# A change to a kernel

A Trainium2 kernel in raw Bass. Each change is traced through the code before it is run; then its result is given, and at the end why.

## The inputs

From the reference program:

~~~python
kernel_name = 'mk_seq_preln_d1_jaxref_r8_0cb931'
~~~

The reference program's inputs, by name, type and shape:

~~~text
L0_attn_x: float32 [4, 512, 128]
L0_attn_W_B: float32 [128, 128]
L0_attn_b_B: float32 [128]
L0_attn_W_C: float32 [128, 128]
L0_attn_b_C: float32 [128]
L0_attn_W_dt1: float32 [128, 32]
L0_attn_b_dt1: float32 [32]
L0_attn_W_dt2: float32 [32, 128]
L0_attn_b_dt2: float32 [128]
L0_attn_omega_base: float32 [128]
L0_attn_D: float32 [128]
L0_attn_W_out: float32 [128, 128]
L0_attn_b_out: float32 [128]
L0_ffn_Wr: float32 [8, 128]
L0_ffn_W1: float32 [8, 512, 128]
L0_ffn_W2: float32 [8, 128, 512]
L0_ffn_W3: float32 [8, 512, 128]
~~~

## The kernel

This version passes the check below. Parts that the changes do not touch are left out, as marked.

~~~python
from contextlib import ExitStack
import math
import numpy as np
import concourse.bass as bass
from concourse import mybir
P = 128
F32 = mybir.dt.float32
F32R = mybir.dt.float32r
BF16 = mybir.dt.bfloat16
I32 = mybir.dt.int32
U32 = mybir.dt.uint32
ALU = mybir.AluOpType
ACT = mybir.ActivationFunctionType
AX = mybir.AxisListType
BATCH, SEQ, DIM = 4, 512, 128
TOKENS = BATCH * SEQ
NT = TOKENS // P
TB = SEQ // P
EXPERTS, FF = 8, 512
NE = EXPERTS - 1
KF = FF // P
TILES = (TOKENS + NE * (P - 1)) // P
REGION = NT
TAIL = TILES - TOKENS // P
SORTED = NE * REGION + TAIL
ROW = DIM + 2
TOKENS_OFF = 2 * TOKENS
EPS = 1e-5
SET_LN_EXP, SET_SILU_SIN = 6, 18
MAGIC = 1.5 * 2.0 ** 23
ZROWS = 2
TWO_PI = 6.283185
def build(nc, x, vecs, b_dt1, rows, w_b, w_c, w_dt1t, w_dt2, w_out, w_rt, w_ff, out, scratch):
    with ExitStack() as ctx:
        def sb(name, shape, dt=F32):
            return ctx.enter_context(nc.sbuf_tensor(name, shape, dt))
        def sem(name):
            return ctx.enter_context(nc.semaphore(name))
        bank = [ctx.enter_context(nc.psum_tensor(f"bank{i}", [P, 512], F32)) for i in range(8)]
# ... lines 40 to 43 left out
        w_e0 = sb("w_e0", [P, 3 * FF])
        stage = sb("stage", [P, 2, 3 * FF])
        vec = sb("vec", [P, 4])
        turn = sb("turn", [P, 1])
        RANKS_AT = TB * EXPERTS
        half_pi = sb("half_pi", [P, 1])
        row = sb("row", [P, 2, DIM])
        ident = sb("ident", [P, P])
        tri = sb("tri", [P, P], BF16)
        ones_bf = sb("ones_bf", [P, P], BF16)
# ... lines 54 to 62 left out
        xnT = sb("xnT", [P, TOKENS])
        one = sb("one", [P, SEQ])
        x2 = xt
        xn2 = sb("xn2", [P, TB, DIM])
        xn2T = xn[:].rearrange("p j d -> p (j d)")
        xn2S = sb("xn2S", [P, SEQ])
        pay = sb("pay", [P, NT, ROW])
        sil = sb("sil", [P, 2, FF])
        hT0 = sb("hT0", [P, KF, SEQ])
        y0 = xnT[:].rearrange("p (j d) -> p j d", d=DIM)
        ex = sb("ex", [P, NT, EXPERTS + 1])
        eq, pos3 = sb("eq", [P, TB, NE]), sb("pos3", [P, TB, NE])
        oh = sb("oh", [P, NT, NE], BF16)
        seen = sb("seen", [P, NE], BF16)
        seen_b = sb("seen_b", [P, NE])
        mx8, mx7, mn = sb("mx8", [P, TB]), sb("mx7", [P, TB]), sb("mn", [P, TB])
        zs, pr, gs = sb("zs", [P, TB]), sb("pr", [P, TB, 2]), sb("gs", [P, TB])
        g0 = sb("g0", [P, NT])
        eidx = sb("eidx", [P, TB, NE])
        starts, magic_starts = sb("starts", [P, NE]), sb("magic_starts", [P, NE])
# ... lines 83 to 91 left out
        SPLIT = 2 * 3 * FF
        HELD = 5
        with ExitStack() as early:
            def eb(name, shape, dt=F32):
                return early.enter_context(nc.sbuf_tensor(name, shape, dt))
            eb("held", [P, HELD * SPLIT])
            r_pos = eb("r_pos", [P, TOKENS])
            r_log = eb("r_log", [P, TOKENS])
            r_abs, cum, kph, tph = (eb(n, [P, SEQ]) for n in ("r_abs", "cum", "kph", "tph"))
            names = ("nf", "naf", "sn", "cs", "cc", "csn", "mr", "mi", "ret")
            nf, naf, sn, cs, cc, csn, mr, mi, ret = (eb(n, [P, SEQ]) for n in names)
            cont = eb("cont", [P, TOKENS])
            CmT = eb("CmT", [P, TOKENS])
        wx = sb("wx", [P, NE, 2, 3 * FF], F32R)
        xs = sb("xs", [P, 2, ROW])
        xh, xl = sb("xh", [P, 2, P], F32R), sb("xl", [P, 2, P], F32R)
        hN = sb("hN", [P, 2, FF])
        hh, hl = sb("hh", [P, 2, FF], F32R), sb("hl", [P, 2, FF], F32R)
        ys = sb("ys", [P, TILES * DIM])
        s_xb = [sem(f"s_x{b}") for b in range(BATCH)]
        s_w, s_v, s_e0, s_zero, w_hi, w_lo = (sem(n) for n in ("s_w", "s_v", "s_e0", "s_zero", "w_hi", "w_lo"))
        s_st = [sem("s_st0"), sem("s_st1")]
        c_ones, c_id, c_pool, c_dve = sem("c_ones"), sem("c_id"), sem("c_pool"), sem("c_dve")
        zeros_set, seen_set, tok_set = sem("zeros_set"), sem("seen_set"), sem("tok_set")
        wdt_mm, wdt_sb, bdt_sb = sem("wdt_mm"), sem("wdt_sb"), sem("bdt_sb")
        ln1_var, ln1_rstd, dstep = sem("ln1_var"), sem("ln1_rstd"), sem("dstep")
        xn_ready, xn_T, xnT_ready = sem("xn_ready"), sem("xn_T"), sem("xnT_ready")
        dt_mm, b_mm, c_mm = sem("dt_mm"), sem("b_mm"), sem("c_mm")
        pos_done, abs_done, exp_done, log_done = sem("pos_done"), sem("abs_done"), sem("exp_done"), sem("log_done")
        cont_done, cm_done, pstep, base_done = sem("cont_done"), sem("cm_done"), sem("pstep"), sem("base_done")
        nf_done, naf_done, sin_done, cos_done = sem("nf_done"), sem("naf_done"), sem("sin_done"), sem("cos_done")
        ret_done, y_mm, x2_done = sem("ret_done"), sem("y_mm"), sem("x2_done")
        ln2_var, ln2_rstd, xn2_done = sem("ln2_var"), sem("ln2_rstd"), sem("xn2_done")
        xn2S_ready = sem("xn2S_ready")
        xn2_T, xn2T_ready, pay_done, lg_mm = sem("xn2_T"), sem("xn2T_ready"), sem("pay_done"), sem("lg_mm")
        h_mm, sil_done, h_done, y0_mm, y0_done = sem("h_mm"), sem("sil_done"), sem("h_done"), sem("y0_mm"), sem("y0_done")
        rt_exp, oh_done, seen_done, rank_mm, rank_read, pos_ready = (
            sem(n) for n in ("rt_exp", "oh_done", "seen_done", "rank_mm", "rank_read", "pos_ready"))
        experts_ready, places_ready = sem("experts_ready"), sem("places_ready")
        z_ready, pay_gate, s_sort = sem("z_ready"), sem("pay_gate"), sem("s_sort")
        base_out, s_base = sem("base_out"), sem("s_base")
        s_xs = [sem("s_xs0"), sem("s_xs1")]
        xs_T, xh_ready, xl_ready, hh_ready, dgate, dh1_mm, dh_mm, dsil, dh, dh_T, hl_ready, dy_mm, dy, dtok = (
            sem(n) for n in ("xs_T", "xh_ready", "xl_ready", "hh_ready", "dgate", "dh1_mm", "dh_mm", "dsil", "dh", "dh_T", "hl_ready", "dy_mm", "dy", "dtok"))
        s_out = sem("s_out")
        def batch(t, b):
            return t[:, bass.ds(b * SEQ, SEQ)]
        def tiles(t, b):
            return t[:, bass.ds(b * TB, TB), :]
        def hold(eng):
            eng.wait_ge(c_id, 1)
        scr_tiles = scratch.rearrange("(t p) c -> t p c", p=P)
        block = ctx.enter_context(nc.Block())
        @block.sync
        def _(sp):
            for b in range(BATCH):
                sp.dma_start(xt[:, b * TB:(b + 1) * TB, :],
                             x[b * SEQ:(b + 1) * SEQ, :].rearrange("(j p) d -> p j d", p=P)).then_inc(s_xb[b], 16)
            sp.dma_start(row[:], rows.partition_broadcast(P)).then_inc(s_v, 16)
            sp.wait_ge(s_w, 16 * 8)
            sp.dma_start(w_e0[:], w_ff[:, 0:3 * FF]).then_inc(s_e0, 16)
            def load_expert(e):
                sp.dma_start(stage[:, (e - 1) % 2, :], w_ff[:, e * 3 * FF:(e + 1) * 3 * FF]).then_inc(s_st[(e - 1) % 2], 16)
            load_expert(1)
            load_expert(2)
            sp.wait_ge(zeros_set, 1)
            sp.dma_start(scratch.rearrange("(p t c) d -> p t (c d)", p=P, c=ZROWS),
                         zrow[:].rearrange("p (o c) -> p o c", o=1).to_broadcast([P, SORTED // ZROWS, ZROWS * ROW])).then_inc(s_zero, 16)
            for e in range(3, EXPERTS):
                sp.wait_ge(w_lo, e - 2)
                load_expert(e)
            sp.wait_ge(base_out, BATCH)
            sp.dma_start(out.rearrange("(j p) d -> p j d", p=P), y0).then_inc(s_base, 16)
            def load_tile(t, q):
                place = sp.value_load(place_of[0:1, bass.ds(t, 1)], min_val=0, max_val=SORTED - 1)
                sp.dma_start(xs[:, q, :], scr_tiles[bass.ds(place, 1)].rearrange("o p c -> (o p) c")).then_inc(s_xs[q], 16)
            sp.wait_ge(places_ready, 1)
            sp.wait_ge(s_sort, 16 * NT)
            for t in range(2):
                load_tile(t, t)
            with sp.Fori(1, TILES // 2) as i:
                for q in range(2):
                    t = 2 * i + q
                    sp.wait_ge(xs_T, t - 1)
                    sp.wait_ge(dgate, t - 1)
                    sp.wait_ge(dtok, t - 1)
                    load_tile(t, q)
        @block.gpsimd
        def _(pool):
            pool.memset(ident[:], 0.0).then_inc(c_ones, 1)
            pool.memset(ones_bf[:], 1.0).then_inc(c_ones, 1)
            pool.memset(minus_half[:], -0.5).then_inc(c_ones, 1)
            pool.memset(one[:], 1.0).then_inc(c_ones, 1)
            pool.wait_ge(c_ones, 4)
            pool.affine_select(out=ident[:], in_=ident[:], compare_op=ALU.not_equal, fill=1.0, base=0,
                               pattern=[[-1, P]], channel_multiplier=1).then_inc(c_id, 1)
            pool.affine_select(out=tri[:], in_=ones_bf[:], compare_op=ALU.is_ge, fill=0.0, base=-1,
# ... lines 189 to 208 left out
            with pool.Fori(0, BATCH // 2) as i:
                for q in range(2):
                    b = 2 * i + q
                    pool.tensor_tensor(xnD[:, q, :, :], tiles(xn, b), row[:, 0:1, :].to_broadcast([P, TB, DIM]), ALU.mult).then_inc(pstep, 1)
                    flat = tiles(xt, b)
                    pool.tensor_tensor(flat, flat, row[:, 1:2, :].to_broadcast([P, TB, DIM]), ALU.add).then_inc(pstep, 1)
                    pool.wait_ge(pstep, 2 * b + 2)
                    pool.tensor_tensor(spare[:], minus_half[:, 0:1], minus_half[:, 0:1], ALU.mult)
                    pool.tensor_tensor(flat, flat, xnD[:, q, :, :], ALU.add).then_inc(base_done, 1)
            def low_parts(e):
                pool.wait_ge(w_hi, e)
                pool.tensor_tensor(wx[:, e - 1, 1, :], stage[:, (e - 1) % 2, :],
                                   wx[:, e - 1, 0, :].bitcast(F32), ALU.subtract).then_inc(w_lo, 1)
            def sort_rows(b):
                pool.wait_ge(pay_gate, b + 1)
                pool.wait_ge(pay_done, b + 1)
                pool.wait_ge(pos_ready, b + 1)
                for j in range(b * TB, (b + 1) * TB):
                    pool.indirect_dma_start(scratch, bass.IndirectOffsetOnAxis(pos_i[:, j:j + 1], 0),
                                            pay[:, j, :], None).then_inc(s_sort, 16)
            low_parts(1)
            for b, experts in enumerate(((2, 3), (4,), (5,), (6,))):
                pool.wait_ge(ln2_var, b + 1)
                pool.tensor_tensor(rstd[:, 0:TB], vpe[:, 0:TB], minus_half[:, 0:TB], ALU.pow).then_inc(ln2_rstd, 1)
                if b == 1:
                    pool.wait_ge(tok_set, 1)
                    pool.wait_ge(s_zero, 16)
                if b:
                    sort_rows(b - 1)
                for e in experts:
                    low_parts(e)
            sort_rows(BATCH - 1)
            low_parts(7)
            pool.wait_ge(s_base, 16)
            for t in range(TILES):
                pool.wait_ge(dtok, t + 1)
                pool.wait_ge(dy, t + 1)
                pool.indirect_dma_start(out, bass.IndirectOffsetOnAxis(ytok[:, t:t + 1], 0),
                                        ys[:, t * DIM:(t + 1) * DIM], None, bounds_check=TOKENS - 1,
                                        oob_is_err=False, compute_op=ALU.add).then_inc(s_out, 16)
            pool.wait_ge(s_out, 16 * TILES)
        @block.scalar
        def _(act):
# ... lines 252 to 254 left out
            def load_table(which):
                act.add_instruction(mybir.InstLoadActFuncSet(
                    name=nc.get_next_instruction_name(), act_func_set_id=which, ins=[], outs=[]))
            load_table(SET_LN_EXP)
            act.wait_ge(wdt_mm, 1)
            act.activation(wdt[:], bank[1][:, 0:DIM], ACT.Copy).then_inc(wdt_sb, 1)
            def keep_turned(b, q):
                hold(act)
                act.wait_ge(xn_T, b + 1)
                act.activation(batch(xnT, b), bank[4 * q][:], ACT.Copy).then_inc(xnT_ready, 1)
            def softplus_and_c(b):
                act.wait_ge(dt_mm, b + 1)
# ... lines 267 to 285 left out
            load_table(SET_SILU_SIN)
            def phase(b, first=False):
                act.wait_ge(nf_done, b + 1)
                if not first:
                    act.wait_ge(ret_done, b)
                act.activation(naf[:], nf[:], ACT.Abs).then_inc(naf_done, 1)
                act.activation(sn[:], nf[:], ACT.Sin, scale=-TWO_PI).then_inc(sin_done, 1)
                act.wait_ge(naf_done, b + 1)
                act.activation(cs[:], naf[:], ACT.Sin, scale=-TWO_PI, bias=half_pi[:, 0:1]).then_inc(cos_done, 1)
            def high_parts(e):
                q = (e - 1) % 2
                act.wait_ge(s_st[q], 16 * ((e + 1) // 2))
                act.activation(wx[:, e - 1, 0, :], stage[:, q, :], ACT.Copy).then_inc(w_hi, 1)
            def keep_norm(b, first=False):
                hold(act)
                act.wait_ge(xn2_done, b + 1)
                act.activation(tiles(pay, b)[:, :, 0:DIM], xn2[:], ACT.Copy).then_inc(pay_done, 1)
                hold(act)
                act.wait_ge(xn2_T, b + 1)
                act.activation(batch(xn2T, b), bank[5][:], ACT.Copy).then_inc(xn2T_ready, 1)
                if not first:
                    act.wait_ge(lg_mm, b)
                act.activation(xn2S[:], bank[5][:], ACT.Copy).then_inc(xn2S_ready, 1)
            def silu0(b, k, first=False):
                act.wait_ge(h_mm, KF * b + k + 1)
                if not first or k >= 2:
                    act.wait_ge(h_done, KF * b + k - 1)
                act.activation(sil[:, k % 2, :], bank[2 * (k % 2)][:], ACT.Silu).then_inc(sil_done, 1)
            def keep_y0(b):
                hold(act)
                act.wait_ge(y0_mm, b + 1)
                act.activation(tiles(y0, b), bank[7][:].rearrange("p (j d) -> p j d", j=TB), ACT.Copy).then_inc(y0_done, 1)
            def exponentials(b):
                load_table(SET_LN_EXP)
                act.wait_ge(z_ready, b + 1)
                act.activation(tiles(ex, b), tiles(ex, b), ACT.Exp).then_inc(rt_exp, 1)
                load_table(SET_SILU_SIN)
            act.wait_ge(c_pool, 2)
            phase(0, True)
            high_parts(1)
            phase(1)
            high_parts(2)
            keep_norm(0, True)
            exponentials(0)
            high_parts(3)
            for b in range(1, BATCH):
                if b + 1 < BATCH:
                    phase(b + 1)
                silu0(b - 1, 0, b == 1)
                silu0(b - 1, 1, b == 1)
                keep_norm(b)
                silu0(b - 1, 2, b == 1)
                silu0(b - 1, 3, b == 1)
                exponentials(b)
                keep_y0(b - 1)
                high_parts(b + 3)
            for k in range(KF):
                silu0(BATCH - 1, k)
            keep_y0(BATCH - 1)
            high_parts(7)
            def turn_x(t, q, i, first=False):
                hold(act)
                act.wait_ge(xs_T, t + 1)
                act.wait_ge(s_xs[q], 16 * (i + 1))
                if not first:
                    act.wait_ge(dh_mm, t - 1)
                act.activation(xh[:, q, :], bank[5][:, 0:P], ACT.Copy).then_inc(xh_ready, 1)
                act.activation(gt[:, bass.ds(t, 1)], xs[:, q, DIM:DIM + 1], ACT.Copy).then_inc(dgate, 1)
            def high_h(t, q, first=False):
                act.wait_ge(dh_T, t + 1)
                if not first:
                    act.wait_ge(dy_mm, t - 1)
                act.activation(hh[:, q, :], bank[4 + 2 * q][:], ACT.Copy).then_inc(hh_ready, 1)
            def silu(t, q, first=False):
                act.wait_ge(dh1_mm, t + 1)
                if not first:
                    act.wait_ge(dh, t - 1)
                act.activation(sil[:, q, :], bank[2 * q][:], ACT.Silu).then_inc(dsil, 1)
            def keep_y(t, q):
                hold(act)
                act.wait_ge(dy_mm, t + 1)
                act.wait_ge(dgate, t + 1)
                act.activation(ys[:, bass.ds(t * DIM, DIM)], bank[7][:, 0:DIM], ACT.Copy,
                               scale=gt[:, bass.ds(t, 1)]).then_inc(dy, 1)
            turn_x(0, 0, 0, True)
# ... lines 371 to 394 left out
        def _(pe):
            mm = pe.matmul
            pe.wait_ge(s_w, 16 * 8)
            mm(bank[1][:, 0:DIM], wd1t[:], wd2[:], start=True, stop=True)
            mm(bank[1][:, DIM:DIM + 1], wd2[:], bd1[:], start=True, stop=True).then_inc(wdt_mm, 1)
            pe.wait_ge(c_id, 1)
            pe.wait_ge(wdt_sb, 1)
            pe.wait_ge(bdt_sb, 1)
            def turn(b, first=False):
                pe.wait_ge(xn_ready, b + 1)
                if not first:
                    pe.wait_ge(xnT_ready, b - 1)
                for j in range(TB):
                    last = pe.transpose(bank[4 * (b % 2)][:, j * P:(j + 1) * P], xn[:, b * TB + j, :], ident[:])
                last.then_inc(xn_T, 1)
            def project(b, first=False):
                pe.wait_ge(xnT_ready, b + 1)
                if not first:
                    pe.wait_ge(abs_done, b)
                    pe.wait_ge(pos_done, b)
                mm(bank[1][:], wdt[:], batch(xnT, b), start=True, stop=True).then_inc(dt_mm, 1)
                if not first:
                    pe.wait_ge(cont_done, b)
                mm(bank[2][:], wB[:], batch(xnT, b), start=True, stop=True).then_inc(b_mm, 1)
                if not first:
                    pe.wait_ge(cm_done, b)
                mm(bank[3][:], wC[:], batch(xnT, b), start=True, stop=True).then_inc(c_mm, 1)
            for b in range(BATCH):
                turn(b, b < 2)
                if b:
                    project(b - 1, b == 1)
            project(BATCH - 1)
            def out_proj(b, first=False):
                pe.wait_ge(ret_done, b + 1)
                if not first:
                    pe.wait_ge(x2_done, b)
                for j in range(TB):
                    last = mm(bank[4][:, j * DIM:(j + 1) * DIM], ret[:, j * P:(j + 1) * P], wO[:], start=True, stop=True)
                last.then_inc(y_mm, 1)
            def turn2(b, first=False):
                pe.wait_ge(xn2_done, b + 1)
                if not first:
                    pe.wait_ge(xn2S_ready, b)
                for j in range(TB):
                    last = pe.transpose(bank[5][:, j * P:(j + 1) * P], xn2[:, j, :], ident[:])
                last.then_inc(xn2_T, 1)
            def logits(b, first=False):
                pe.wait_ge(xn2S_ready, b + 1)
                if not first:
                    pe.wait_ge(z_ready, b)
                    pe.wait_ge(rank_read, b)
                for j in range(TB):
                    last = mm(bank[6][:, j * EXPERTS:(j + 1) * EXPERTS], xn2S[:, j * P:(j + 1) * P], wR[:], start=True, stop=True)
                last.then_inc(lg_mm, 1)
            def hidden0(b, k, first=False):
                if not first or k >= 2:
                    pe.wait_ge(h_done, KF * b + k - 1)
                pair = 2 * (k % 2)
                mm(bank[pair][:], w_e0[:, k * P:(k + 1) * P], batch(xn2T, b), start=True, stop=True)
                mm(bank[pair + 1][:], w_e0[:, FF + k * P:FF + (k + 1) * P], batch(xn2T, b), start=True, stop=True).then_inc(h_mm, 1)
            def down0(b, first=False):
                pe.wait_ge(h_done, KF * (b + 1))
                if not first:
                    pe.wait_ge(y0_done, b)
                for j in range(TB):
                    for k in range(KF):
                        last = mm(bank[7][:, j * DIM:(j + 1) * DIM], hT0[:, k, j * P:(j + 1) * P],
                                  w_e0[:, 2 * FF + k * DIM:2 * FF + (k + 1) * DIM], start=(k == 0), stop=(k == KF - 1))
                last.then_inc(y0_mm, 1)
            def ranks(b):
                pe.wait_ge(oh_done, b + 1)
                pe.wait_ge(z_ready, b + 1)
                if b:
                    pe.wait_ge(seen_done, b)
                else:
                    pe.wait_ge(seen_set, 1)
                at = RANKS_AT
                past = seen[:].rearrange("p (o e) -> p o e", o=1).to_broadcast([P, TB, NE])
                mm(bank[6][:, at:at + TB * NE], tri[:], tiles(oh, b), start=True, stop=False)
                mm(bank[6][:, at:at + TB * NE], ones_bf[:], past, start=False, stop=False)
                for j in range(TB - 1):
                    after = oh[:, b * TB + j:b * TB + j + 1, :].to_broadcast([P, TB - 1 - j, NE])
                    last = mm(bank[6][:, at + (j + 1) * NE:at + TB * NE], ones_bf[:], after, start=False, stop=(j == TB - 2))
                if b == BATCH - 1:
                    at += TB * NE
                    mm(bank[6][:, at:at + NE], ones_bf[:], seen[:], start=True, stop=False)
                    for j in range(TB):
                        last = mm(bank[6][:, at:at + NE], ones_bf[:], oh[:, b * TB + j, :], start=False, stop=(j == TB - 1))
                last.then_inc(rank_mm, 1)
            out_proj(0, True)
            turn2(0, True)
            logits(0, True)
            pe.wait_ge(s_e0, 16)
            pe.wait_ge(pos_done, BATCH)
            pe.wait_ge(cont_done, BATCH)
            pe.wait_ge(cm_done, BATCH)
            for b in range(1, BATCH):
                out_proj(b)
                hidden0(b - 1, 0, b == 1)
                ranks(b - 1)
                hidden0(b - 1, 1, b == 1)
                turn2(b)
                hidden0(b - 1, 2, b == 1)
                logits(b)
                hidden0(b - 1, 3, b == 1)
                down0(b - 1, b == 1)
            hidden0(BATCH - 1, 0)
            ranks(BATCH - 1)
            hidden0(BATCH - 1, 1)
            hidden0(BATCH - 1, 2)
            hidden0(BATCH - 1, 3)
            down0(BATCH - 1)
            def turn_x(t, q, i, first=False):
                pe.wait_ge(s_xs[q], 16 * (i + 1))
                if not first:
                    pe.wait_ge(xl_ready, t)
                pe.transpose(bank[5][:, 0:P], xs[:, q, 0:DIM], ident[:]).then_inc(xs_T, 1)
            PARTS = ((0, 0), (1, 0), (0, 1))
            def weights(e, part, at, n):
                return wx[:, bass.ds(e, 1), part, at:at + n].rearrange("p o n -> p (o n)")
            def up(bk, m, e, t, q):
                for n, (low, part) in enumerate(PARTS):
                    last = mm(bank[bk][:], (xh, xl)[low][:, q, :], weights(e, part, m * FF, FF), start=(n == 0), stop=(n == 2))
                return last
            def expert(t):
                return pe.value_load(expert_of[0:1, bass.ds(t, 1)], min_val=0, max_val=NE - 1)
            def turn_h(t, q, first=False):
                pe.wait_ge(dh, t + 1)
                if not first:
                    pe.wait_ge(hl_ready, t - 1)
                for k in range(KF):
                    last = pe.transpose(bank[4 + 2 * q][:, k * P:(k + 1) * P], hN[:, q, k * P:(k + 1) * P], ident[:])
                last.then_inc(dh_T, 1)
            def down(t, q, first=False):
                e = expert(t)
                pe.wait_ge(hl_ready, t + 1)
                if not first:
                    pe.wait_ge(dy, t)
                n = 0
                for k in range(KF):
                    for low, part in PARTS:
                        last = mm(bank[7][:, 0:DIM], (hh, hl)[low][:, q, k * P:(k + 1) * P],
                                  weights(e, part, 2 * FF + k * DIM, DIM), start=(n == 0), stop=(n == 3 * KF - 1))
                        n += 1
                last.then_inc(dy_mm, 1)
            def tile_step(t, q, i_next, number=2, more=True):
                e = expert(t)
                if more:
                    turn_x(t + 1, 1 - q, i_next)
                pe.wait_ge(xl_ready, t + 1)
                if number == 2:
                    pe.wait_ge(dh, t - 1)
                up(2 * q, 0, e, t, q).then_inc(dh1_mm, 1)
                if number:
                    turn_h(t - 1, 1 - q, number == 1)
                up(2 * q + 1, 1, e, t, q).then_inc(dh_mm, 1)
            pe.wait_ge(experts_ready, 1)
            pe.wait_ge(w_lo, NE)
            turn_x(0, 0, 0, True)
            pe.wait_ge(y0_done, BATCH)
            tile_step(0, 0, 0, number=0)
            tile_step(1, 1, 1, number=1)
            tile_step(2, 0, 1)
            down(0, 0, True)
            with pe.Fori(1, TILES // 2 - 1) as i:
                for q in (1, 0):
                    t = 2 * i + 2 - q
                    tile_step(t, q, i + 1)
                    down(t - 2, q)
            t = TILES - 1
            tile_step(t, 1, 0, more=False)
            down(t - 2, 1)
            turn_h(t, 1)
# ... lines 568 to 570 left out
        def _(dve):
            count = [0]
            def link(ins):
                count[0] += 1
                ins.then_inc(dstep, 1)
                dve.wait_ge(dstep, count[0])
            def statistics(n):
                for j in range(n):
                    last = dve.bn_aggr(mv[:, j, :], st[:, j, :])
                link(last)
                return dve.tensor_scalar(vpe[:, 0:n], mv[:, 0:n, 1:2].rearrange("p n o -> p (n o)"), EPS, None, ALU.add)
# ... lines 582 to 590 left out
            def normalise(b):
                dve.wait_ge(ln1_rstd, b + 1)
                for j in range(b * TB, (b + 1) * TB):
                    last = dve.tensor_scalar(xn[:, j, :], xt[:, j, :], mv[:, j, 0:1], rstd[:, j:j + 1],
                                             ALU.subtract, ALU.mult)
                last.then_inc(xn_ready, 1)
            def contents(b):
                dve.wait_ge(abs_done, b + 1)
                dve.tensor_scalar(batch(r_pos, b), bank[1][:], bdt[:, 0:1], 0.0, ALU.add, ALU.max).then_inc(pos_done, 1)
                dve.wait_ge(b_mm, b + 1)
                dve.scalar_tensor_tensor(out=batch(cont, b), in0=bank[2][:], scalar=vec[:, 0:1], in1=batch(xnT, b),
                                         op0=ALU.add, op1=ALU.mult).then_inc(cont_done, 1)
            for b in range(BATCH):
                normalise(b)
            def phases(b):
                dve.wait_ge(log_done, b + 1)
                link(dve.tensor_tensor_scan(cum[:], batch(r_pos, b), batch(r_log, b), 0.0, ALU.add, ALU.add))
                dve.tensor_scalar(tph[:], cum[:], turn[:, 0:1], None, ALU.mult)
                link(dve.tensor_scalar(kph[:], cum[:], turn[:, 0:1], MAGIC, ALU.mult, ALU.add))
                if b:
                    dve.wait_ge(sin_done, b)
                    dve.wait_ge(naf_done, b)
                dve.scalar_tensor_tensor(out=nf[:], in0=kph[:], scalar=MAGIC, in1=tph[:],
                                         op0=ALU.subtract, op1=ALU.subtract).then_inc(nf_done, 1)
            def memory_sin(b):
                dve.wait_ge(sin_done, b + 1)
                link(dve.tensor_tensor(csn[:], batch(cont, b), sn[:], ALU.mult))
                link(dve.tensor_tensor_scan(mi[:], one[:], csn[:], 0.0, ALU.mult, ALU.add))
            def memory_cos(b):
                dve.wait_ge(cos_done, b + 1)
                link(dve.tensor_tensor(cc[:], batch(cont, b), cs[:], ALU.mult))
                link(dve.tensor_tensor_scan(mr[:], one[:], cc[:], 0.0, ALU.mult, ALU.add))
            def retrieve(b):
                link(dve.tensor_tensor(csn[:], mi[:], sn[:], ALU.mult))
                link(dve.tensor_tensor(cc[:], mr[:], cs[:], ALU.mult))
                link(dve.tensor_tensor(mr[:], cc[:], csn[:], ALU.add))
                dve.wait_ge(cm_done, b + 1)
                if b:
                    dve.wait_ge(y_mm, b)
                dve.tensor_tensor(ret[:], mr[:], batch(CmT, b), ALU.mult).then_inc(ret_done, 1)
            def residual(b):
                dve.wait_ge(y_mm, b + 1)
                dve.wait_ge(base_done, b + 1)
                dve.tensor_tensor(tiles(x2, b), bank[4][:].rearrange("p (j d) -> p j d", j=TB), tiles(xt, b),
                                  ALU.add).then_inc(x2_done, 1)
                dve.wait_ge(x2_done, b + 1)
                for j in range(TB):
                    last = dve.bn_stats(st[:, j:j + 1, :], x2[:, b * TB + j:b * TB + j + 1, :])
                link(last)
                statistics(TB).then_inc(ln2_var, 1)
            def normalise2(b):
                dve.wait_ge(ln2_rstd, b + 1)
                if b:
                    dve.wait_ge(xn2_T, b)
                    dve.wait_ge(pay_done, b)
                for j in range(TB):
                    last = dve.tensor_scalar(xn2[:, j, :], x2[:, b * TB + j, :], mv[:, j, 0:1], rstd[:, j:j + 1],
                                             ALU.subtract, ALU.mult)
                last.then_inc(xn2_done, 1)
            def over(t, n):
                return t[:].rearrange("p (j o) -> p j o", o=1).to_broadcast([P, TB, n])
            def choose(b):
                dve.wait_ge(lg_mm, b + 1)
                lg = bank[6][:, 0:TB * EXPERTS].rearrange("p (j e) -> p j e", j=TB)
                chosen = lg[:, :, 1:EXPERTS]
                link(dve.tensor_reduce(mx7[:], chosen, AX.X, ALU.max))
                dve.tensor_tensor(mx8[:], lg[:, :, 0:1].rearrange("p j o -> p (j o)"), mx7[:], ALU.max)
                link(dve.tensor_tensor(eq[:], chosen, over(mx7, NE), ALU.is_equal))
                dve.tensor_tensor(tiles(ex, b)[:, :, EXPERTS:EXPERTS + 1].rearrange("p j o -> p (j o)"), mx7[:], mx8[:], ALU.subtract)
                link(dve.scalar_tensor_tensor(out=eq[:], in0=eq[:], scalar=-16.0, in1=eidx[:], op0=ALU.mult, op1=ALU.add))
                dve.tensor_tensor(tiles(ex, b)[:, :, 0:EXPERTS], lg, over(mx8, EXPERTS), ALU.subtract).then_inc(z_ready, 1)
                link(dve.tensor_reduce(mn[:], eq[:], AX.X, ALU.min))
                dve.tensor_tensor(tiles(oh, b), eq[:], over(mn, NE), ALU.is_equal).then_inc(oh_done, 1)
            def positions(b):
                dve.wait_ge(rank_mm, b + 1)
                rank = bank[6][:, RANKS_AT:RANKS_AT + TB * NE].rearrange("p (j e) -> p j e", j=TB)
                dve.tensor_tensor(pos3[:], rank, tiles(oh, b), ALU.mult).then_inc(rank_read, 1)
                dve.wait_ge(rank_read, b + 1)
                link(dve.tensor_reduce(pos[:], pos3[:], AX.X, ALU.add))
                dve.tensor_copy(pos_i[:, b * TB:(b + 1) * TB], pos[:]).then_inc(pos_ready, 1)
            def count_seen(b):
                link(dve.tensor_reduce(seen_b[:], tiles(oh, b).rearrange("p j e -> p e j"), AX.X, ALU.add))
                dve.tensor_tensor(seen[:], seen[:], seen_b[:], ALU.add).then_inc(seen_done, 1)
            def gates(b):
                dve.wait_ge(rt_exp, b + 1)
                exb = tiles(ex, b)
                link(dve.tensor_reduce(zs[:], exb[:, :, 0:EXPERTS], AX.X, ALU.add))
                link(dve.reciprocal(zs[:], zs[:]))
                for n, c in enumerate((0, EXPERTS)):
                    last = dve.tensor_tensor(pr[:, :, n:n + 1], exb[:, :, c:c + 1], over(zs, 1), ALU.mult)
                link(last)
                two = [pr[:, :, n:n + 1].rearrange("p j o -> p (j o)") for n in range(2)]
                link(dve.tensor_tensor(gs[:], two[0], two[1], ALU.add))
                link(dve.tensor_scalar(gs[:], gs[:], 1e-9, None, ALU.max))
                link(dve.reciprocal(gs[:], gs[:]))
                dve.tensor_tensor(tiles(pay, b)[:, :, DIM:DIM + 1].rearrange("p j o -> p (j o)"), two[1], gs[:],
                                  ALU.mult).then_inc(pay_gate, 1)
                link(dve.tensor_tensor(g0[:, b * TB:(b + 1) * TB], two[0], gs[:], ALU.mult))
            def hidden0(b, k):
                dve.wait_ge(sil_done, KF * b + k + 1)
                if b and k == 0:
                    dve.wait_ge(y0_mm, b)
                dve.tensor_tensor(hT0[:, k, :], sil[:, k % 2, :], bank[2 * (k % 2) + 1][:], ALU.mult).then_inc(h_done, 1)
            def add_expert0(b):
                dve.wait_ge(y0_done, b + 1)
                for j in range(b * TB, (b + 1) * TB):
                    last = dve.scalar_tensor_tensor(out=y0[:, j, :], in0=y0[:, j, :], scalar=g0[:, j:j + 1], in1=x2[:, j, :],
                                                    op0=ALU.mult, op1=ALU.add)
                last.then_inc(base_out, 1)
            dve.wait_ge(c_dve, 1)
            dve.wait_ge(c_ones, 4)
            contents(0)
            contents(1)
            phases(0)
            contents(2)
            contents(3)
# ... lines 707 to 715 left out
            memory_cos(1)
            choose(0)
            retrieve(1)
            for b in range(1, BATCH):
                more = b + 1 < BATCH
                if more:
                    phases(b + 1)
                residual(b)
                gates(b - 1)
                hidden0(b - 1, 0)
                normalise2(b)
                positions(b - 1)
                count_seen(b - 1)
                if more:
                    memory_sin(b + 1)
                hidden0(b - 1, 1)
                if more:
                    memory_cos(b + 1)
                hidden0(b - 1, 2)
                if more:
                    retrieve(b + 1)
                choose(b)
                hidden0(b - 1, 3)
            b = BATCH - 1
            positions(b)
            at = RANKS_AT + TB * NE
            link(dve.tensor_scalar(ntile[:], bank[6][:, at:at + NE], 1.0 / P, (P - 1.0) / P - 0.5 + 0.5 / P, ALU.mult, ALU.add))
            link(dve.tensor_scalar(ntile[:], ntile[:], MAGIC, None, ALU.add))
            link(dve.tensor_tensor(ntile[:], ntile[:], magic_starts[:], ALU.subtract))
            gates(b)
            link(dve.tensor_tensor_scan(tends[:], one[:, 0:NE], ntile[:], 0.0, ALU.mult, ALU.add))
            ends, skips = (t[:].rearrange("p (o e) -> p o e", o=1).to_broadcast([P, TILES, NE]) for t in (tends, spare_tiles))
            dve.tensor_scalar(spare_tiles[:], ntile[:], -1.0, float(REGION), ALU.mult, ALU.add)
            link(dve.tensor_tensor(tcmp[:], tno[:], ends, ALU.is_ge))
            link(dve.tensor_reduce(texp[:], tcmp[:], AX.X, ALU.add))
            dve.tensor_scalar(expert_of[:], texp[:], NE - 1.0, None, ALU.min).then_inc(experts_ready, 1)
            link(dve.tensor_tensor(tcmp[:], tcmp[:], skips, ALU.mult))
            link(dve.tensor_reduce(tskip[:], tcmp[:], AX.X, ALU.add))
            dve.tensor_tensor(place_of[:], tskip[:], tno[:, :, 0:1].rearrange("p t o -> p (t o)"), ALU.add).then_inc(places_ready, 1)
            hidden0(b, 0)
            hidden0(b, 1)
            add_expert0(0)
            hidden0(b, 2)
            add_expert0(1)
            hidden0(b, 3)
            add_expert0(2)
            add_expert0(3)
            def token(t, q, i):
                dve.wait_ge(s_xs[q], 16 * (i + 1))
                dve.tensor_scalar(ytok[:, bass.ds(t, 1)], xs[:, q, DIM + 1:DIM + 2], float(TOKENS_OFF), None,
                                  ALU.add).then_inc(dtok, 1)
            def low_x(t, q, first=False):
                dve.wait_ge(xh_ready, t + 1)
                if not first:
                    dve.wait_ge(dh_mm, t - 1)
                dve.tensor_tensor(xl[:, q, :], bank[5][:, 0:P], xh[:, q, :].bitcast(F32), ALU.subtract).then_inc(xl_ready, 1)
            def low_h(t, q, first=False):
                dve.wait_ge(hh_ready, t + 1)
                if not first:
                    dve.wait_ge(dy_mm, t - 1)
                dve.tensor_tensor(hl[:, q, :], bank[4 + 2 * q][:], hh[:, q, :].bitcast(F32), ALU.subtract).then_inc(hl_ready, 1)
            def hidden(t, q, first=False):
                dve.wait_ge(dsil, t + 1)
                dve.wait_ge(dh_mm, t + 1)
                if not first:
                    dve.wait_ge(dh_T, t - 1)
                dve.tensor_tensor(hN[:, q, :], sil[:, q, :], bank[2 * q + 1][:], ALU.mult).then_inc(dh, 1)
# ... lines 783 to 805 left out
_OUT = (BATCH, SEQ, DIM)
def kernel(**a):
    import concourse.bacc as _bacc
    from concourse.bass_utils import run_bass_kernel_spmd as _run
    def col(v):
        return np.ascontiguousarray(np.asarray(v).reshape(-1, 1))
# ... lines 812 to 829 left out
    for name, v in put.items():
        v = np.ascontiguousarray(v)
        arrays[name + "_in"] = v
        args.append(nc.dram_tensor(name + "_in", v.shape, mybir.dt.from_np(v.dtype), kind="ExternalInput").ap())
    out = nc.dram_tensor("out_0", [TOKENS, DIM], F32, kind="ExternalOutput").ap()
    scratch = nc.dram_tensor("sorted_rows", [SORTED * P, ROW], F32, kind="Internal").ap()
# ... lines 836 to 839 left out
~~~

## The check

Each version is built for the chip and then run in the instruction-level simulator with its race detector on. The run must end, and the outputs must be finite and agree with the reference within bounds. A version can fail by a data race, a semaphore race, a deadlock, NaN or inf, wrong values, a read of memory that it has not written, or a refusal by the build. The simulator fills memory that was never written with NaN and refuses most reads of bytes that still belong to an earlier tile.

## Change 1, to the kernel above

~~~diff
--- before.py
+++ after.py
@@ -69,6 +69,7 @@
         pay = sb("pay", [P, NT, ROW])
         sil = sb("sil", [P, 2, FF])
         hT0 = sb("hT0", [P, KF, SEQ])
+        y0T = sb("y0T", [P, SEQ])
         y0 = xnT[:].rearrange("p (j d) -> p j d", d=DIM)
         ex = sb("ex", [P, NT, EXPERTS + 1])
         eq, pos3 = sb("eq", [P, TB, NE]), sb("pos3", [P, TB, NE])
@@ -124,7 +125,8 @@
         ln2_var, ln2_rstd, xn2_done = sem("ln2_var"), sem("ln2_rstd"), sem("xn2_done")
         xn2S_ready = sem("xn2S_ready")
         xn2_T, xn2T_ready, pay_done, lg_mm = sem("xn2_T"), sem("xn2T_ready"), sem("pay_done"), sem("lg_mm")
-        h_mm, sil_done, h_done, y0_mm, y0_done = sem("h_mm"), sem("sil_done"), sem("h_done"), sem("y0_mm"), sem("y0_done")
+        h_mm, sil_done, h_done, down0_mm = sem("h_mm"), sem("sil_done"), sem("h_done"), sem("down0_mm")
+        y0T_ready, y0_T = sem("y0T_ready"), sem("y0_T")
         rt_exp, oh_done, seen_done, rank_mm, rank_read, pos_ready = (
             sem(n) for n in ("rt_exp", "oh_done", "seen_done", "rank_mm", "rank_read", "pos_ready"))
         experts_ready, places_ready = sem("experts_ready"), sem("places_ready")
@@ -227,7 +229,8 @@
                     pool.indirect_dma_start(scratch, bass.IndirectOffsetOnAxis(pos_i[:, j:j + 1], 0),
                                             pay[:, j, :], None).then_inc(s_sort, 16)
             low_parts(1)
-            for b, experts in enumerate(((2, 3), (4,), (5,), (6,))):
+            low_parts(2)
+            for b, experts in enumerate(((3,), (4,), (5,), (6, 7))):
                 pool.wait_ge(ln2_var, b + 1)
                 pool.tensor_tensor(rstd[:, 0:TB], vpe[:, 0:TB], minus_half[:, 0:TB], ALU.pow).then_inc(ln2_rstd, 1)
                 if b == 1:
@@ -238,7 +241,6 @@
                 for e in experts:
                     low_parts(e)
             sort_rows(BATCH - 1)
-            low_parts(7)
             pool.wait_ge(s_base, 16)
             for t in range(TILES):
                 pool.wait_ge(dtok, t + 1)
@@ -312,9 +314,10 @@
                     act.wait_ge(h_done, KF * b + k - 1)
                 act.activation(sil[:, k % 2, :], bank[2 * (k % 2)][:], ACT.Silu).then_inc(sil_done, 1)
             def keep_y0(b):
-                hold(act)
-                act.wait_ge(y0_mm, b + 1)
-                act.activation(tiles(y0, b), bank[7][:].rearrange("p (j d) -> p j d", j=TB), ACT.Copy).then_inc(y0_done, 1)
+                act.wait_ge(down0_mm, KF * (b + 1))
+                if b:
+                    act.wait_ge(y0_T, b)
+                act.activation(y0T[:], bank[7][:], ACT.Copy).then_inc(y0T_ready, 1)
             def exponentials(b):
                 load_table(SET_LN_EXP)
                 act.wait_ge(z_ready, b + 1)
@@ -323,11 +326,12 @@
             act.wait_ge(c_pool, 2)
             phase(0, True)
             high_parts(1)
+            high_parts(2)
             phase(1)
-            high_parts(2)
+            high_parts(3)
             keep_norm(0, True)
             exponentials(0)
-            high_parts(3)
+            high_parts(4)
             for b in range(1, BATCH):
                 if b + 1 < BATCH:
                     phase(b + 1)
@@ -338,11 +342,11 @@
                 silu0(b - 1, 3, b == 1)
                 exponentials(b)
                 keep_y0(b - 1)
-                high_parts(b + 3)
+                if b + 4 < EXPERTS:
+                    high_parts(b + 4)
             for k in range(KF):
                 silu0(BATCH - 1, k)
             keep_y0(BATCH - 1)
-            high_parts(7)
             def turn_x(t, q, i, first=False):
                 hold(act)
                 act.wait_ge(xs_T, t + 1)
@@ -446,21 +450,23 @@
                 for j in range(TB):
                     last = mm(bank[6][:, j * EXPERTS:(j + 1) * EXPERTS], xn2S[:, j * P:(j + 1) * P], wR[:], start=True, stop=True)
                 last.then_inc(lg_mm, 1)
-            def hidden0(b, k, first=False):
-                if not first or k >= 2:
+            def hidden0(b, k):
+                if b or k >= 2:
                     pe.wait_ge(h_done, KF * b + k - 1)
                 pair = 2 * (k % 2)
                 mm(bank[pair][:], w_e0[:, k * P:(k + 1) * P], batch(xn2T, b), start=True, stop=True)
                 mm(bank[pair + 1][:], w_e0[:, FF + k * P:FF + (k + 1) * P], batch(xn2T, b), start=True, stop=True).then_inc(h_mm, 1)
-            def down0(b, first=False):
-                pe.wait_ge(h_done, KF * (b + 1))
-                if not first:
-                    pe.wait_ge(y0_done, b)
+            def down0(b, k):
+                pe.wait_ge(h_done, KF * b + k + 1)
+                if b and k == 0:
+                    pe.wait_ge(base_out, b)
+                mm(bank[7][:], w_e0[:, 2 * FF + k * DIM:2 * FF + (k + 1) * DIM], hT0[:, k, :],
+                   start=(k == 0), stop=(k == KF - 1)).then_inc(down0_mm, 1)
+            def turn_y0(b):
+                pe.wait_ge(y0T_ready, b + 1)
                 for j in range(TB):
-                    for k in range(KF):
-                        last = mm(bank[7][:, j * DIM:(j + 1) * DIM], hT0[:, k, j * P:(j + 1) * P],
-                                  w_e0[:, 2 * FF + k * DIM:2 * FF + (k + 1) * DIM], start=(k == 0), stop=(k == KF - 1))
-                last.then_inc(y0_mm, 1)
+                    last = pe.transpose(bank[7][:, j * P:(j + 1) * P], y0T[:, j * P:(j + 1) * P], ident[:])
+                last.then_inc(y0_T, 1)
             def ranks(b):
                 pe.wait_ge(oh_done, b + 1)
                 pe.wait_ge(z_ready, b + 1)
@@ -490,20 +496,28 @@
             pe.wait_ge(cm_done, BATCH)
             for b in range(1, BATCH):
                 out_proj(b)
-                hidden0(b - 1, 0, b == 1)
+                if b >= 2:
+                    turn_y0(b - 2)
+                hidden0(b - 1, 0)
                 ranks(b - 1)
-                hidden0(b - 1, 1, b == 1)
+                hidden0(b - 1, 1)
                 turn2(b)
-                hidden0(b - 1, 2, b == 1)
+                down0(b - 1, 0)
+                hidden0(b - 1, 2)
                 logits(b)
-                hidden0(b - 1, 3, b == 1)
-                down0(b - 1, b == 1)
-            hidden0(BATCH - 1, 0)
-            ranks(BATCH - 1)
-            hidden0(BATCH - 1, 1)
-            hidden0(BATCH - 1, 2)
-            hidden0(BATCH - 1, 3)
-            down0(BATCH - 1)
+                down0(b - 1, 1)
+                hidden0(b - 1, 3)
+                down0(b - 1, 2)
+                down0(b - 1, 3)
+            b = BATCH - 1
+            hidden0(b, 0)
+            ranks(b)
+            turn_y0(b - 1)
+            hidden0(b, 1)
+            for k in range(KF):
+                down0(b, k)
+                if k + 2 < KF:
+                    hidden0(b, k + 2)
             def turn_x(t, q, i, first=False):
                 pe.wait_ge(s_xs[q], 16 * (i + 1))
                 if not first:
@@ -528,7 +542,9 @@
             def down(t, q, first=False):
                 e = expert(t)
                 pe.wait_ge(hl_ready, t + 1)
-                if not first:
+                if first:
+                    pe.wait_ge(base_out, BATCH)
+                else:
                     pe.wait_ge(dy, t)
                 n = 0
                 for k in range(KF):
@@ -551,7 +567,7 @@
             pe.wait_ge(experts_ready, 1)
             pe.wait_ge(w_lo, NE)
             turn_x(0, 0, 0, True)
-            pe.wait_ge(y0_done, BATCH)
+            turn_y0(BATCH - 1)
             tile_step(0, 0, 0, number=0)
             tile_step(1, 1, 1, number=1)
             tile_step(2, 0, 1)
@@ -688,13 +704,14 @@
                 link(dve.tensor_tensor(g0[:, b * TB:(b + 1) * TB], two[0], gs[:], ALU.mult))
             def hidden0(b, k):
                 dve.wait_ge(sil_done, KF * b + k + 1)
-                if b and k == 0:
-                    dve.wait_ge(y0_mm, b)
+                if b:
+                    dve.wait_ge(down0_mm, KF * (b - 1) + k + 1)
                 dve.tensor_tensor(hT0[:, k, :], sil[:, k % 2, :], bank[2 * (k % 2) + 1][:], ALU.mult).then_inc(h_done, 1)
             def add_expert0(b):
-                dve.wait_ge(y0_done, b + 1)
-                for j in range(b * TB, (b + 1) * TB):
-                    last = dve.scalar_tensor_tensor(out=y0[:, j, :], in0=y0[:, j, :], scalar=g0[:, j:j + 1], in1=x2[:, j, :],
+                dve.wait_ge(y0_T, b + 1)
+                for j in range(TB):
+                    last = dve.scalar_tensor_tensor(out=y0[:, b * TB + j, :], in0=bank[7][:, j * P:(j + 1) * P],
+                                                    scalar=g0[:, b * TB + j:b * TB + j + 1], in1=x2[:, b * TB + j, :],
                                                     op0=ALU.mult, op1=ALU.add)
                 last.then_inc(base_out, 1)
             dve.wait_ge(c_dve, 1)
@@ -722,6 +739,8 @@
                     phases(b + 1)
                 residual(b)
                 gates(b - 1)
+                if b >= 2:
+                    add_expert0(b - 2)
                 hidden0(b - 1, 0)
                 normalise2(b)
                 positions(b - 1)
@@ -737,6 +756,7 @@
                 choose(b)
                 hidden0(b - 1, 3)
             b = BATCH - 1
+            hidden0(b, 0)
             positions(b)
             at = RANKS_AT + TB * NE
             link(dve.tensor_scalar(ntile[:], bank[6][:, at:at + NE], 1.0 / P, (P - 1.0) / P - 0.5 + 0.5 / P, ALU.mult, ALU.add))
@@ -752,14 +772,10 @@
             link(dve.tensor_tensor(tcmp[:], tcmp[:], skips, ALU.mult))
             link(dve.tensor_reduce(tskip[:], tcmp[:], AX.X, ALU.add))
             dve.tensor_tensor(place_of[:], tskip[:], tno[:, :, 0:1].rearrange("p t o -> p (t o)"), ALU.add).then_inc(places_ready, 1)
-            hidden0(b, 0)
-            hidden0(b, 1)
-            add_expert0(0)
-            hidden0(b, 2)
-            add_expert0(1)
-            hidden0(b, 3)
-            add_expert0(2)
-            add_expert0(3)
+            add_expert0(b - 1)
+            for k in range(1, KF):
+                hidden0(b, k)
+            add_expert0(b)
             def token(t, q, i):
                 dve.wait_ge(s_xs[q], 16 * (i + 1))
                 dve.tensor_scalar(ytok[:, bass.ds(t, 1)], xs[:, q, DIM + 1:DIM + 2], float(TOKENS_OFF), None,
~~~

### Trace

1. The diff, hunk by hunk.
   - New SBUF buffer `y0T` [P, SEQ], 2 KiB per partition.
   - `y0_mm` and `y0_done` go. `down0_mm`, `y0T_ready` and `y0_T` come.
   - Pool: low parts become 1, 2, then (3), (4), (5), (6, 7).
   - ACT: `keep_y0` copies bank 7 to `y0T`. High parts move earlier: 1, 2, 3, 4, then `b + 4`.
   - PE: `hidden0` loses `first`. `down0(b, k)` makes a transposed result in bank 7. `turn_y0` transposes it back into bank 7. The loop and tail are reordered.
   - PE expert stage: `down` first waits `base_out`. `turn_y0(BATCH - 1)` replaces the `y0_done` wait.
   - DVE: `hidden0` waits `down0_mm`. `add_expert0` reads bank 7 and writes `y0`. Its calls move.

2. Shapes of the new product. The stationary operand is `w_e0[:, 2 * FF + k * DIM:...]`, [128 ff, 128 d], and the moving operand is `hT0[:, k, :]`, [128 ff, 512]. The output is [128 d, 512 tokens], exactly one bank of 2 KiB, with `start=(k == 0)`. The four transposes turn [d, 128 tokens] into [tokens, d] in column block j, and `add_expert0` reads block j with `g0` column `b * TB + j`. The values are right, and DVE may read one PSUM tensor beside SBUF `x2`.

3. Do other groups disturb the open accumulation in bank 7? Between `down0(b, 0)` and `down0(b, 3)` PE writes banks 0 to 3 and 6 only. The Trainium skill (PSUM) limits the clearing by `first_mm` to the bank written, so the partial sum survives.

4. Who owns bank 7 for b = 0 and 1? ACT reads after `down0_mm` 4; PE `turn_y0(0)` waits `y0T_ready` 1; DVE reads after `y0_T` 1; `down0(1, 0)` waits `base_out` 1. Every handover has a wait. `y0T` is rewritten only after `act.wait_ge(y0_T, b)`. Both are closed.

5. `hT0[:, k, :]` is rewritten at b = 1, k = 0 after `down0_mm` 1, at b = 2, k = 2 after 7, and at b = 3, k = 3 after 12. Each number is that of the matmul that read the same k one batch before. Closed.

6. `y0` lies over `xnT`. The first write is in DVE trip b = 2. By then DVE has passed `cm_done` 3 in `retrieve(2)`, and batch 0 of `xnT` was last read by the `project(0)` and `contents(0)` instructions long before. That region is free.

7. Early `wx` writes lie over the `early` buffers. `held` covers 5 * 3072 = 15360 floats, so experts 1 to 5 touch nothing live. Expert 6 covers 15360 to 18432, which is `r_pos` and part of `r_log`; expert 7 runs to 21504, the end of `tph`. `high_parts(6)` now stands at the end of ACT trip b = 2, after `phase(3)` waited `nf_done` 4. That increment follows the last scan and the last read of `kph` and `tph`. The region is free in time.

8. Stage chain. `high_parts(3)` needs load 3, which waits `w_lo` 1, and `low_parts(1)` needs only `w_hi` 1. Load 4 needs `w_lo` 2, supplied by the new `low_parts(2)` ahead of the Pool loop. Load 5 needs 3 (Pool trip 0), load 6 needs 4 (trip 1), load 7 needs 5 (trip 2). `low_parts(7)` in trip 3 needs `w_hi` 7, given by ACT trip b = 3. The pace holds. The omitted Pool lines before its Fori cannot be judged.

9. Loop order, b = 2. DVE `add_expert0(0)` waits `y0_T` 1; PE gives it after `out_proj(2)`, needing `y0T_ready` 1 from ACT at the end of trip 1, which needs `down0_mm` 4 and so `h_done` 4, from DVE at the end of trip 1. No cycle. At b = 3 the same holds with counts one batch higher.

10. Tail, first part. DVE `hidden0(3, 0)` needs `sil_done` 13 and `down0_mm` 9, both reachable. `ranks(3)` feeds `positions(3)`; `turn_y0(2)` feeds `add_expert0(2)`, which raises `base_out` to 3. `down0(3, 0)` waits `base_out` 3 and `h_done` 13. The steps k = 1 to 3 follow, `down0_mm` reaches 16 and ACT raises `y0T_ready` to 4.

11. Tail, last batch. DVE `add_expert0(3)` waits `y0_T` 4. Which PE instruction supplies it? `turn_y0(BATCH - 1)`, standing after this line:
    `turn_x(0, 0, 0, True)`
    Its first instruction is `pe.wait_ge(s_xs[q], 16 * (i + 1))`, so PE needs `s_xs[0]` at 16.

12. Who raises `s_xs[0]`? Only `load_tile` on the SP queue, whose first call comes after `sp.wait_ge(base_out, BATCH)`, the DMA to `out`, `places_ready` and `s_sort`. So SP needs `base_out` 4 before it issues tile 0.

13. Closing the circle: SP waits `base_out` 4, from DVE `add_expert0(3)`; DVE waits `y0_T` 4, from PE `turn_y0(3)`; PE waits in `turn_x(0, ...)` for `s_xs[0]` 16, from SP. Does another increment break it? `y0_T` rises only in `turn_y0`, called for 0, 1, 2 before this point, so it stands at 3. `base_out` rises once per `add_expert0`, so it stands at 3. In the earlier code `y0_done` came from ACT after `down0(3)`, ahead of `turn_x(0)` on PE, so SP was free of this link.

14. Other places. `down`'s first wait on `base_out` 4 lies beyond the blocked point. The space total cannot be formed because allocations are omitted; growth is 2 KiB. The dropped `hold(act)` only waited `c_id` 1 and ordered nothing in bank 7.

15. Weighing. The data handovers close. The three-engine cycle of SP, DVE and PE depends on no timing and is met on every schedule after batch 3's down projection, before any sorted tile is loaded. The forecast is a run that stops with these engines waiting on each other.

Verdict before the run: it deadlocks (chance of passing: 3 in 100).

### Result

The version deadlocked.

~~~text
DeadlockException: Deadlock detected!
simulate(): machine quiescent with 23 timeline(s) still parked — deadlock:
  core 0 I-1059: parked on SemWait { wait: SyncWait { sync_type: semaphore, id: 173, ant_name: Some("s_xs0"), wait_mode: sem_ge_imm, wait_value: Some(16), wait_reg: None }, receive_overhead_ns: 29 }
  core 0 I-2345: parked on SemWait { wait: SyncWait { sync_type: semaphore, id: 159, ant_name: Some("y0_T"), wait_mode: sem_ge_imm, wait_value: Some(4), wait_reg: None }, receive_overhead_ns: 7 }
[cut]
~~~

## Trying a fix

Steps 11 to 13 found this cycle: I-1059 is parked on `s_xs0` at 16, PE's wait in `turn_x(0, 0, 0, True)`, and I-2345 on `y0_T` at 4, DVE's in `add_expert0(3)`. The last `turn_y0` must precede PE's wait for the tile.

~~~diff
--- before.py
+++ after.py
@@ -567,6 +567,6 @@
             pe.wait_ge(experts_ready, 1)
             pe.wait_ge(w_lo, NE)
+            turn_y0(BATCH - 1)
             turn_x(0, 0, 0, True)
-            turn_y0(BATCH - 1)
             tile_step(0, 0, 0, number=0)
             tile_step(1, 1, 1, number=1)
~~~

`turn_y0(3)` needs only `y0T_ready` 4, which ACT gives after `down0_mm` 16, so `y0_T` 4, `base_out` 4 and then `s_xs[0]` 16 can follow. Counts and space stay the same. The preceding waits on `experts_ready` and `w_lo` 7 do not need the sorted tiles. Banks 0 to 3 are free because `down0(3, 3)` waited `h_done` 16, and `down(0)` waits `base_out` 4 for bank 7. A fault in the expert stage, not reached before, is the remaining risk. Chance of passing: 91 in 100.

The patched version passed the check.

The pass confirms for the simulator that the reordered waits close, the expert stage included; the patched version was not run on a chip. The patch cures the fault and keeps the whole change. It gives up only that `turn_x(0, 0, 0, True)` may run before the last `turn_y0`. "must precede" is too strong: `sp.wait_ge(base_out, BATCH)` and its store could instead stand behind SP's first two `load_tile` calls.

## Why change 1 failed

The rule comes from the code: a queue cannot pass its own unmet wait, so a wait that stands early on a queue also holds back everything behind it. Before the change the same SP lines were safe. The last `y0_done` came from ACT after `down0(BATCH - 1)`, already issued on PE before `turn_x`, so `base_out` needed no sorted tile. A chip would hang too; the Trainium skill's page on debugging hangs names unsatisfiable semaphore waits as a cause (not run).

The trace in hindsight. The trace's forecast was right, and steps 11 to 13 decided it. The recount agrees: `w_lo` 1 to 5 for loads 3 to 7, `down0_mm` 1, 7, 12 and 9, and 15360 to 18432 to 21504 floats for experts 6 and 7. Step 8 left open the omitted Pool lines, and step 14 the space total. The patched version passed with the handovers of bank 7, `hT0` and `wx` unchanged, which settles those doubts for the simulator.

To carry over. When a producer is moved behind another wait on its queue, follow that wait through the other queues and check that none of them first needs what the moved producer supplies, here a store's wait standing ahead of the loads.
